# A change to a kernel

A Trainium2 kernel in raw Bass. Each change is traced through the code before it is run; then its result is given, and at the end why.

## The inputs

From the reference program:

~~~python
kernel_name = 'mk_prb_d2_jaxref_r8_9ec310'
~~~

The reference program's inputs, by name, type and shape:

~~~text
L0_attn_x: float32 [2, 1024, 128]
L0_attn_wq: float32 [128, 128]
L0_attn_wk: float32 [128, 128]
L0_attn_wv: float32 [128, 128]
L0_attn_wgq: float32 [128, 64]
L0_attn_wgk: float32 [128, 64]
L0_attn_wgv: float32 [128, 64]
L0_attn_r_out_w: float32 [64, 128]
L0_attn_gate_local_w: float32 [16, 8]
L0_attn_gate_remote_w: float32 [16, 8]
L0_attn_w_out: float32 [128, 128]
L0_ffn_wg: float32 [128, 8]
L0_ffn_w1: float32 [8, 128, 512]
L0_ffn_b1: float32 [8, 512]
L0_ffn_w2: float32 [8, 512, 128]
L0_ffn_b2: float32 [8, 128]
L1_attn_Wq: float32 [128, 128]
L1_attn_bq: float32 [128]
L1_attn_Wk: float32 [128, 128]
L1_attn_bk: float32 [128]
L1_attn_Wv: float32 [128, 128]
L1_attn_bv: float32 [128]
L1_attn_Wo: float32 [128, 128]
L1_attn_bo: float32 [128]
L1_ffn_Wgate: float32 [128, 8]
L1_ffn_bgate: float32 [8]
L1_ffn_W1: float32 [8, 128, 256]
L1_ffn_b1: float32 [8, 256]
L1_ffn_W2: float32 [8, 128, 256]
L1_ffn_b2: float32 [8, 256]
L1_ffn_Wg: float32 [8, 256, 256]
L1_ffn_bg: float32 [8, 256]
L1_ffn_Wl: float32 [8, 256, 256]
L1_ffn_bl: float32 [8, 256]
L1_ffn_W3: float32 [8, 256, 128]
L1_ffn_b3: float32 [8, 128]
~~~

## The kernel

This version passes the check below. Parts that the changes do not touch are left out, as marked.

~~~python
from contextlib import ExitStack
import numpy as np
import concourse.bass as bass
from concourse import mybir
F32 = mybir.dt.float32
BF16 = mybir.dt.bfloat16
I32 = mybir.dt.int32
U32 = mybir.dt.uint32
ALU = mybir.AluOpType
ACT = mybir.ActivationFunctionType
X = mybir.AxisListType.X
P = 128
B, S = 2, 1024
N = B * S
T = N // P
E = 8
WIN = 32
NLAT = 64
CH = 256
NCH = S // CH
NC = B * NCH
NB = CH // WIN
NP2 = NB // 2
UL, UG = NP2, CH // P
U = UL + UG
NU = NC * U
HD = 8
HG = 4
LH = 8
# ... lines 30 to 36 stand in the diff
NEG = -1e30
F0 = 512
CAP = N // E
J0 = E * CAP // P
F1 = 256
J1 = 2 * N // P + E - 1
W12, WGL, W3 = 2 * F1, 4 * F1, 2 * P
# ... lines 44 to 50 stand in the diff
at = 128 * len(WEIGHTS)
for name, width in (("wgq", 64), ("wgk", 64), ("wgv", 64), ("wg", 8), ("Wgate", 8), ("glw", 1), ("grw", 1), ("bq", 1)):
    COL[name] = at
    at += width
NW = at
CF = {}
at = 0
for name, width in (("ident", 128), ("heads", 128), ("heads_hgd", 128), ("mine", 4), ("mine_u", 4), ("gk_head", 8), ("rep8", 8), ("rep4", 4), ("rep2", 2), ("later", 64), ("head", P // 8), ("iota_e", 8), ("iota_j", J1),
                    ("trash0", J0), ("trash1", J1), ("reset", 128), ("thresholds", 16), ("thresholds_one", E), ("row_high", 1), ("row_low", T), ("part", 1)):
    CF[name] = at
    at += width
NCF = at
CB = {}
at = 0
for name, width in (("before", 128), ("not_after", 128), ("ones", 128), ("iota", 128), ("spread", 128), ("local", 512), ("first", 512)):
    CB[name] = at
    at += width
NCB = at
def constants():
    p = np.arange(P)
    f = {"ident": np.eye(P), "heads": p[:, None] // HD == p[None] // HD}
    c = np.arange(P)
    head_of = 4 * (c // 8 % 4) + c // 32
    f["heads_hgd"] = p[:, None] // HD == head_of[None]
    f["mine"] = (p[:, None] // HD % 4 == np.arange(4)[None]) / np.sqrt(np.float32(HD))
    f["mine_u"] = p[:, None] // 32 == np.arange(4)[None]
    f["gk_head"] = (p[:, None] // HD == np.arange(LH)[None]) * (NLAT / S / np.sqrt(np.float32(HD)))
    for r in (8, 4, 2):
        f[f"rep{r}"] = (p[:, None] // (P // r) == np.arange(r)[None]) * (NLAT / S)
    f["later"] = np.where(np.arange(64)[None] > p[:, None] - 64, NEG, 0)
    f["head"] = p[:, None] // HD == np.arange(P // HD)[None]
    f["iota_e"] = np.broadcast_to(np.arange(E), (P, E))
    f["iota_j"] = np.broadcast_to(np.arange(J1), (P, J1))
    f["trash0"] = N + P * np.arange(J0)[None] + p[:, None]
    f["trash1"] = 1 + 2 * N + P * np.arange(J1)[None] + p[:, None]
    f["reset"] = np.broadcast_to(np.arange(P) % T != 0, (P, P))
    f["thresholds"] = np.broadcast_to(P * np.arange(16), (P, 16))
    f["thresholds_one"] = np.ones((P, E))
    n = np.arange(2 * T)[None]
    f["row_high"] = 1 + p[:, None]
    f["row_low"] = np.broadcast_to(n[:, 0:T], (P, T))
    f["part"] = p[:, None]
    b = {"before": p[:, None] < p[None], "not_after": np.where(p[:, None] < p[None], 0, -1), "ones": np.ones((P, P)), "iota": np.broadcast_to(p, (P, P))}
    i = p[:, None] % WIN
    b["spread"] = p[:, None] == p[None] % WIN
    j = np.arange(64)[None]
    local = (j > i) & (j <= i + WIN)
    b["local"] = np.where(np.tile(local, (1, 8)), 0, NEG)
    b["first"] = np.where(np.tile(np.concatenate([local & (j >= WIN), local], 1), (1, 4)), 0, NEG)
    cf, cb = np.zeros((P, NCF), np.float32), np.zeros((P, NCB), mybir.dt.np(BF16))
    for src, dst, cols in ((f, cf, CF), (b, cb, CB)):
        for k, v in src.items():
            dst[:, cols[k]:cols[k] + v.shape[1]] = v
    return cf, cb
class Steps:
    def __init__(self, eng, sem):
        self.eng, self.sem, self.n, self.base = eng, sem, 0, 0
    def __call__(self, ins):
        self.mark(ins)
        self.wait()
    def mark(self, ins):
        ins.then_inc(self.sem, 1)
        self.n += 1
    def wait(self, back=0):
        self.eng.wait_ge(self.sem, self.base + (self.n - back))
def tile_turns(eng, step):
    for i in range(J1 + 4):
        step(0, i, True)
def expert_reader(eng, te):
    loaded = {}
    def expert_of(q, k):
        key = (id(q), k)
        if key not in loaded:
            loaded[key] = (q, eng.value_load(te[0:1, bass.ds(4 * q + k, 1)], min_val=0, max_val=E - 1))
        return loaded[key][1]
    return expert_of
def program(nc, ins, out):
    ctx = ExitStack()
    def sb(name, shape, dt=F32):
        return ctx.enter_context(nc.sbuf_tensor(name, shape, dt))
# ... lines 131 to 137 left out
    with ctx:
# ... lines 139 to 235 left out
        s_to, s_kneg, s_qneg, s_ids, s_gated, s_added = (sem(n) for n in ("scatter_rows", "k_clipped", "q_clipped", "parts_in_slots", "y0_gated", "y0_added"))
# ... lines 237 to 249 left out
        s_att, s_attT, s_near, s_rrem, s_remt, s_remT, s_rem, s_mixr, s_mix, s_proj, s_x1 = (sem(n) for n in (
# ... lines 251 to 351 left out
        def _(pool):
# ... lines 353 to 420 left out
            def add_rows(n, i):
# ... lines 422 to 425 left out
                pool.wait_ge(s_x1, n - 1)
                pool.tensor_tensor(x[:, tiles_, :], x[:, tiles_, :], xn[:, tiles_, :], ALU.add).then_inc(s_added, 1)
            windows(0)
            split_heads(0)
            for n in range(NC):
# ... lines 431 to 436 left out
                if n in (BACK, BACK + 1):
                    for i in range(2 * (n - BACK), 2 * (n - BACK) + 2):
                        add_rows(n, i)
                if n == FFN0_AFTER - 1:
# ... lines 441 to 444 left out
                if n == FFN0_AFTER:
# ... lines 446 to 514 left out
        def _(act):
# ... lines 516 to 616 left out
            for n in range(NC):
# ... lines 618 to 652 left out
                if n == FFN0_AFTER:
# ... lines 654 to 725 left out
        def _(pe):
# ... lines 727 to 787 left out
            def queries(n):
                if n:
                    pe.wait_ge(s_vd, 2 * n)
                if n == FFN0_AFTER + 2:
# ... lines 792 to 887 left out
            def experts():
                g = U * (FFN0_AFTER + 1)
# ... lines 890 to 892 left out
                for e in range(E):
                    pe.wait_ge(s_we[e % NWE], 32 * (e // NWE + 1))
                    pe.wait_ge(s_xgT, e + 1)
                    for f in range(4):
                        if e == 0 and f < 2:
                            pe.wait_ge(s_exp, g - 1 + f)
                        if e == 0 and f >= 2:
                            pe.wait_ge(s_or, UG * FFN0_AFTER + f - 1)
# ... lines 901 to 908 left out
                    else:
                        pe.wait_ge(s_vd, 2 * FFN0_AFTER + 4)
                        pe.wait_ge(s_x1, FFN0_AFTER)
# ... lines 912 to 942 left out
            for n in range(NC):
                more = n + 1 < NC
                g = U * n
                if n != FFN0_AFTER + 1:
# ... lines 947 to 952 left out
                if n >= 2:
                    pe.wait_ge(s_x1, n - 1)
# ... lines 955 to 963 left out
                if n and n != FFN0_AFTER + 1:
# ... lines 965 to 1007 left out
                if n == 1:
                    pe.wait_ge(s_x1, 1)
                    inverse()
                if n == FFN0_AFTER:
# ... lines 1012 to 1020 left out
            pe.wait_ge(s_x1, NC - 1)
# ... lines 1022 to 1125 left out
        def _(dve):
# ... lines 1127 to 1268 left out
                dve.tensor_copy(lg[:].rearrange("p t e -> p (t e)"), bank[5][:, 0:T * E]).then_inc(s_lgread, 1)
                dve.wait_ge(s_lgread, 1)
                best(m1, id1, oh)
                tt(ta[:], lg[:], over_e(m1[:]), ALU.subtract)
                dve.sem_inc(s_gin, 1)
                count(oh)
            def place():
                dve.wait_ge(s_gexp, 1)
                reduce(esum[:], tb[:], ALU.add)
                own(dve.reciprocal(gate[:], esum[:]))
                own_position(oh, own_pos[:])
                ts(keep[:], own_pos[:], float(CAP), ALU.is_lt)
                tt(gate[:], gate[:], keep[:], ALU.mult)
                stt(slot[:, 0, :], id1[:], float(CAP), own_pos[:], ALU.mult, ALU.add)
                ts(keep[:], keep[:], float(-2 * N), ALU.mult, float(2 * N), ALU.add)
                tt(slot[:, 0, :], slot[:, 0, :], keep[:], ALU.add)
            dve.wait_ge(s_zero, 7)
            att = att_flat.rearrange("p (g d) -> p g d", d=HD)
            def sums(n):
                b, at = n // NCH, n % NCH
                src = xnT[:, b, WIN + CH * at:WIN + CH * at + CH].rearrange("p (n k) -> p n k", k=S // NLAT)
                own(dve.tensor_reduce(sumT[:, b, 16 * at:16 * at + 16], src, X, ALU.add))
                reps = REPS[at]
                if n:
                    dve.wait_ge(s_k, n + 1)
                dve.tensor_copy(sumR[:].rearrange("p (r n) -> p r n", r=reps),
                                sumT[:, b, 0:P // reps].unsqueeze(1).broadcast_to([P, reps, P // reps])).then_inc(s_sum, 1)
            def shift(g):
                n, u = divmod(g, U)
                parts, each = (8, 64) if u < UL else (LH, P // REPS[n % NCH])
                s3 = bank[g % 2][:, 0:parts * each].rearrange("p (b j) -> p b j", j=each)
                dve.wait_ge(s_S, g + 1)
                dve.tensor_reduce(rmax[:, g % 2, :], s3, X, ALU.max).then_inc(s_max, 1)
                dve.wait_ge(s_max, g + 1)
                if g >= 2:
                    dve.wait_ge(s_tr, g - 1)
                dve.tensor_tensor(shifted[:, g % 2, 0:parts * each].rearrange("p (b j) -> p b j", j=each), s3,
                                  rmax[:, g % 2, :].unsqueeze(2).broadcast_to([P, parts, each]), ALU.subtract).then_inc(s_sub, 1)
            def local_out(n):
                dve.wait_ge(s_ol, UL * n + UL)
                own(dve.reciprocal(rsum[:], oall[:, :, 32]))
                for hh in range(HG):
                    rows = slice(32 * hh, 32 * hh + 32)
                    last = dve.tensor_tensor(att[rows], oall[rows, :, HD * hh:HD * hh + HD], rsum[rows].unsqueeze(2).broadcast_to([32, NB * 4, HD]), ALU.mult)
                last.then_inc(s_att, 1)
                dve.wait_ge(s_att, n + 1)
                dve.transpose(attT_flat, att_flat).then_inc(s_attT, 1)
            def remote_out(n, t):
                g, reps = U * n + UL + t, REPS[n % NCH]
                dve.wait_ge(s_pv, g + 1)
                o = bank[4 + g % 2][:, 0:P * LH // reps].rearrange("p (g x) -> p g x", x=P)[:, :, 0:9 * reps].rearrange("p g (r o) -> p g r o", o=9)
                if n or t:
                    dve.wait_ge(s_or, UG * n + t)
                dve.reciprocal(rrem[:].rearrange("p (g r) -> p g r", r=reps), o[:, :, :, HD]).then_inc(s_rrem, 1)
                dve.wait_ge(s_rrem, UG * n + t + 1)
                if t == 0 and n:
                    dve.wait_ge(s_remt, n)
                to = remn[:].rearrange("p (h s d) -> p h s d", s=4, d=HD)[:, :, 2 * t:2 * t + 2, :].rearrange("p h g d -> p g h d")
                sums_ = rrem[:].rearrange("p (g h) -> p g h", g=2)
                for a in range(2):
                    if reps == 8:
                        v_ = o[:, 0, 4 * a:4 * a + 4, 0:HD]
                    elif reps == 4:
                        v_ = o[:, a, :, 0:HD]
                    else:
                        v_ = o[:, 2 * a:2 * a + 2, :, 0:HD]
                    to_, s_ = to[:, a], sums_[:, a]
                    if reps == 2:
                        to_, s_ = to_.rearrange("p (g r) d -> p g r d", r=2), s_.rearrange("p (g r) -> p g r", r=2)
                    last = dve.tensor_tensor(to_, v_, s_.unsqueeze(len(v_.shape) - 1).broadcast_to(list(v_.shape)), ALU.mult)
                last.then_inc(s_or, 1)
            def near_part(n):
                dve.wait_ge(s_attT, n + 1)
                dve.wait_ge(s_tg, n + 1)
                dve.scalar_tensor_tensor(near[:], tg[:, n % 2, 0, :], 1.0, attT_flat, ALU.add, ALU.mult).then_inc(s_near, 1)
            def mixed(n):
                dve.wait_ge(s_rem, n + 1)
                dve.scalar_tensor_tensor(mix[:], tg[:, n % 2, 1, :], 1.0, bank[7][:, 0:CH], ALU.add, ALU.mult).then_inc(s_mixr, 1)
                dve.wait_ge(s_mixr, n + 1)
                dve.wait_ge(s_near, n + 1)
                dve.tensor_tensor(mix[:], mix[:], near[:], ALU.add).then_inc(s_mix, 1)
            def onto_stream(n):
                dve.wait_ge(s_proj, n + 1)
                if n >= BACK:
                    dve.wait_ge(s_added, 4)
                xs = x[:, 2 * n:2 * n + 2, :]
                dve.tensor_tensor(xs, xs, bank[7][:, 0:CH].rearrange("p (t d) -> p t d", d=P), ALU.add).then_inc(s_x1, 1)
            def experts():
                for j in range(J0):
                    e, s = divmod(j, 2)
                    dve.wait_ge(s_y, j + 1)
                    dve.tensor_tensor(rows0[:, j, :], bank[6 + s][:, 0:P], b2e[:, e % NWE, :], ALU.add).then_inc(s_ysb, 1)
            dve.wait_ge(s_xTs, 4)
            sums(0)
            shift(0)
            shift(1)
            for n in range(NC):
                more = n + 1 < NC
                g = U * n
                if n == FFN0_AFTER + 1:
                    remote_out(n - 1, 0)
                    remote_out(n - 1, 1)
                    experts()
                shift(g + 2)
                if n == 0:
                    choose_expert()
                elif n != FFN0_AFTER + 1:
                    remote_out(n - 1, 0)
                shift(g + 3)
                if n and n != FFN0_AFTER + 1:
                    remote_out(n - 1, 1)
                if n == 1:
                    one_hot_slots(5)
                shift(g + 4)
                if n:
                    near_part(n - 1)
                else:
                    positions()
                if n == 1:
                    one_hot_slots(10, 5)
                shift(g + 5)
                if n:
                    mixed(n - 1)
                else:
                    place()
                if n == 1:
                    one_hot_slots(T, 10)
                if n == BACK + 1:
                    spread(slice(0, 8))
                if n == NC - 1:
                    dve.wait_ge(s_x1, NC - 2)
                    statistics(range(8, 12))
                    spread(slice(8, 12))
                if more:
                    shift(g + 6)
                    sums(n + 1)
                if n == 0:
                    slot_factors(0, T, J0)
                if more:
                    shift(g + 7)
                if n:
                    onto_stream(n - 1)
                if n == BACK:
                    dve.wait_ge(s_added, 2)
                    statistics(range(0, 8))
                if n == 1:
                    invert()
                local_out(n)
            dve.wait_ge(s_x1, NC - 1)
            statistics(range(12, 14))
            remote_out(NC - 1, 0)
            remote_out(NC - 1, 1)
            first, rest = slice(0, 8), slice(8, 16)
            dve.wait_ge(s_lg, 2)
            read_logits(first, bank[6])
            dve.wait_ge(s_lgread, 2)
            near_part(NC - 1)
            best(m1, id1, oh, first)
            mixed(NC - 1)
            onto_stream(NC - 1)
            dve.wait_ge(s_x1, NC)
            statistics(range(14, 16))
            spread(slice(12, 16))
            for t in (12, 14):
                last = dve.tensor_scalar(xn[:, t, :], x[:, t, :], mv[:, t, 0:1], rstd[:, t:t + 1], ALU.subtract, ALU.mult)
            last.then_inc(s_xn, 1)
            second_best(first)
            dve.wait_ge(s_lg, 3)
            read_logits(rest, bank[5])
            dve.wait_ge(s_lgread, 3)
            best(m1, id1, oh, rest)
            second_best(rest)
            own(dve.tensor_tensor(chosen_bf[:].rearrange("p e t -> p t e"), oh, oh2, ALU.add))
            own(dve.tensor_tensor_scan(upto_bf[:].rearrange("p e t -> p (e t)"), c("reset", P),
                                       chosen_bf[:].rearrange("p e t -> p (e t)"), 0.0, ALU.mult, ALU.add))
            dve.sem_inc(s_cnt, 1)
            tt(e21[:], m2[:], m1[:], ALU.subtract)
            dve.sem_inc(s_gin, 1)
            dve.wait_ge(s_pos, 2)
            tt(over[:], bank[7][:, P:P + E].unsqueeze(2).broadcast_to([P, E, 16]), c("thresholds", 16).unsqueeze(1).broadcast_to([P, E, 16]), ALU.is_gt)
            reduce(tiles[:], over[:], ALU.add)
            own(dve.tensor_tensor_scan(tiles_end[:], c("thresholds_one", E), tiles[:], 0.0, ALU.mult, ALU.add))
            tt(base[:], tiles_end[:], tiles[:], ALU.subtract)
            stt(pos[:], base[:].unsqueeze(2).broadcast_to([P, E, T]), float(P), bank[7][:, 0:P].rearrange("p (e t) -> p e t", t=T), ALU.mult, ALU.add)
            tt(placed[:], ohs[:], pos[:].rearrange("p e t -> p t e").unsqueeze(1).broadcast_to([P, 2, T, E]), ALU.mult)
            shape = [P, J1, E - 1]
            tt(passed[:], c("iota_j", J1).unsqueeze(2).broadcast_to(shape), tiles_end[:, 0:E - 1].unsqueeze(1).broadcast_to(shape), ALU.is_ge)
            reduce(te_f[:], passed[:], ALU.add)
            dve.tensor_copy(te[:], te_f[:]).then_inc(s_te, 1)
            reduce(slot[:], placed[:], ALU.add)
            slot_factors(1, 2 * T, J1)
            tokens_at_slots()
            sources()
            def query_sum(i):
                dve.wait_ge(s_qe, i + 1)
                q_ = qf[:, 512 * i:512 * i + 512]
                dve.tensor_tensor(q_, q_, qe[:, 512 * i:512 * i + 512], ALU.add).then_inc(s_qf, 1)
            for b_ in range(B):
                sums_ = bank[2 + b_]
                dve.wait_ge(s_kvsum, 8 * b_ + 8)
                own(dve.tensor_copy(ksum[:, b_:b_ + 1], sums_[:, P:P + 1]))
                stt(kvx[:, b_, 0:P], rows1[:, P:2 * P], ksum[:, b_:b_ + 1], sums_[:, 0:P], ALU.mult, ALU.add)
                own.mark(dve.tensor_tensor(kvx[:, b_, 0:P], kvx[:, b_, 0:P], c("heads", P), ALU.mult))
                own(dve.tensor_scalar(kvx[:, b_, P:], c("head", NH), ksum[:, b_:b_ + 1], None, ALU.mult))
                dve.sem_inc(s_kvx, 1)
                if b_ == 0:
                    query_sum(0)
            targets()
            def normalised(j):
                dve.wait_ge(s_num, j + 1)
                num = num_bank[:, 0:2 * (P + NH)].rearrange("p (t c) -> p t c", t=2)
                ts(den[:].rearrange("p (t h) -> p t h", t=2), num[:, :, P:], 1e-6, ALU.max)
                own(dve.reciprocal(rden[:], den[:]))
                if j:
                    dve.wait_ge(s_aTt, j)
                for t in range(2):
                    last = dve.tensor_tensor(at1[:, P * t:P * t + P].rearrange("p (h d) -> p h d", d=HD),
                                             num[:, t, 0:P].rearrange("p (h d) -> p h d", d=HD),
                                             rden[:, NH * t:NH * t + NH].unsqueeze(2).broadcast_to([P, NH, HD]), ALU.mult)
                last.then_inc(s_at, 1)
            def attention_added(j):
                dve.wait_ge(s_o1, j + 1)
                xs = x[:, 2 * j:2 * j + 2, :]
                dve.tensor_tensor(xs, xs, mix_bank[:, 2 * P:].rearrange("p (t d) -> p t d", d=P), ALU.add).then_inc(s_x2, 1)
            dve.wait_ge(s_b3, 16 * E)
            dve.wait_ge(s_bcol, 1)
            expert_of = expert_reader(dve, te)
# ... lines 1496 to 1577 left out
~~~

## The check

Each version is built for the chip and then run in the instruction-level simulator with its race detector on. The run must end, and the outputs must be finite and agree with the reference within bounds. A version can fail by a data race, a semaphore race, a deadlock, NaN or inf, wrong values, a read of memory that it has not written, or a refusal by the build. The simulator fills memory that was never written with NaN and refuses most reads of bytes that still belong to an earlier tile.

## Change 1, to the kernel above

~~~diff
--- before.py
+++ after.py
@@ -30,7 +30,7 @@
 REPS = (8, 4, 2, 2)
 NQ = N // 512
 NPAIR = T // 2
-BACK = 5
+BACK = 4
 WARM = {"values": 3, "start": 8, "turn_x": 2}
 NH = P // HD
 VW = HD + 1
@@ -44,7 +44,7 @@
 BIAS1 = 4 * F1 + P
 WS = W3
 NBC = 4 * F1 // P
-FFN0_AFTER = 3
+FFN0_AFTER = 2
 NWE = 3
 WEIGHTS = ["wq", "wk", "wv", "wout", "rout", "Wq", "Wk", "Wv", "Wo"]
 COL = {name: 128 * i for i, name in enumerate(WEIGHTS)}
~~~

### Trace

1. The diff has two hunks.
 - Hunk 1: `BACK` goes from 5 to 4. It moves `add_rows` on Pool, the `s_added` wait in `onto_stream`, `statistics(range(0, 8))` and `spread(slice(0, 8))`. Buffers `x` and `xn`; semaphores `s_x1`, `s_added`.
 - Hunk 2: `FFN0_AFTER` goes from 3 to 2. It moves the first expert layer on Pool, ACT, PE and DVE. Banks 6 and 7, `rows0`; semaphores `s_exp`, `s_or`, `s_vd`, `s_x1`, `s_y`.

2. Constants: `NCH` = 4, `NC` = 8, `UL` = 4, `UG` = 2, `U` = 6, `T` = 16. A chunk n covers tiles 2n and 2n+1 of `x`, from `xs = x[:, 2 * n:2 * n + 2, :]`.

3. Hunk 2, PE expert waits. `g = U * (FFN0_AFTER + 1)` = 18. `pe.wait_ge(s_exp, g - 1 + f)` asks 17 and 18, which are units of chunk 2 and do not run past it. `pe.wait_ge(s_or, UG * FFN0_AFTER + f - 1)` asks 5 and 6. DVE at n = 3 runs `remote_out(n - 1, 0)` and `remote_out(n - 1, 1)` before `experts()`, and these bring `s_or` to 2·2+1 = 5 and then 6. Those printed counts move together with the constant.

4. Does `pe.wait_ge(s_x1, FFN0_AFTER)` = 2 form a cycle? The second increment is `onto_stream(1)`, late in DVE's n = 2, ahead of the DVE experts at n = 3. DVE reaches it without `experts()`. No cycle shows in the printed lines.

5. Does the earlier start overtake the inverse permutation? PE runs `inverse()` at n = 1 after `s_x1` ≥ 1, and DVE runs `invert()` at n = 1 after `onto_stream(0)`. Pool's block is now `n == FFN0_AFTER - 1`, that is 1 instead of 2, so Pool meets it in the very iteration that makes the slots. Its waits (lines 441 to 444), and whether Pool work for chunk 2 stands before or after it, are left out. This stays open and cannot carry a verdict.

6. Hunk 1: which tiles does each `add_rows` call touch? The definition of `tiles_` is left out, but two uses fix it. The calls have i = 0..3 over 16 tiles, and DVE at `n == BACK` does `dve.wait_ge(s_added, 2)` before `statistics(range(0, 8))`. Two adds therefore finish tiles 0..7, so i = 0 and i = 1 together cover those eight, four per call in the natural split.

7. Old values, for the rule. Pool at n = 5 waits `s_x1` ≥ 4, so chunks 0..3 are on the stream, tiles 0..7: exactly what i = 0, 1 rewrite. At n = 6 it waits for 5, so chunk 4 (tiles 8, 9) is in; chunks 5 and up are held by `if n >= BACK: dve.wait_ge(s_added, 4)`. Every chunk is ordered on one side or the other.

8. New values. Pool at n = 4 calls `add_rows(4, 0)` and `add_rows(4, 1)`, with `pool.wait_ge(s_x1, n - 1)` = 3. Three increments mean chunks 0, 1, 2, tiles 0..5. The two calls rewrite tiles 0..7, including tiles 6 and 7 of chunk 3.

9. Who else writes tiles 6 and 7? DVE at n = 4 runs `onto_stream(3)`: `xs = x[:, 6:8, :]`, read and written, adding `bank[7]`. Its guard is `if n >= BACK`, 3 >= 4, false, so it waits only `s_proj` ≥ 4. Its increment is the fourth of `s_x1`, and Pool asked for three.

10. Could another edge order the pair? On DVE `wait_ge(s_added, 2)` stands after `onto_stream(n - 1)`, too late. In the other direction Pool's wait is satisfied by `onto_stream(2)` at DVE's n = 3. The engines have independent instruction streams that only semaphores order, as the Trainium skill's architecture page states. Lines 422 to 425 may hold further waits for gathered or gated rows, but no printed line ties them to chunk 3's projection. Both operations read, add and write the same bytes of `x`, so an overlap can also lose one addition.

11. Pool at n = 5: `add_rows(5, 2)` and `(5, 3)` wait for 4 and take tiles 8..15. `onto_stream(4)` has 4 >= 4 and waits for `s_added` 4, so those tiles are safe. `s_added` = 4 needs only `s_x1` = 4 from `onto_stream(3)`, so this wait does not close a printed cycle. The hole is chunk 3 alone: 2·(`BACK` − 1) tiles are secured and eight are needed, giving six.

12. Weighing: the printed expert waits on PE scale with `FFN0_AFTER`; the early Pool block at n = 1 is an undecided risk of a hang. The shown fault is Pool's add over tiles 6 and 7 unordered with DVE's `onto_stream(3)`. The race detector is forecast to report it, ahead of any wrong values.

Verdict before the run: it fails with a data race (chance of passing: 6 in 100).

### Result

The version failed with a data race.

~~~text
RaceCondition: Single-core race (core 0)
READ(x) without proper synchronization with prior op WRITE(x) which is Pool instruction #141, but this READ is only synchronized with Pool instructions through #137.
Prior Instruction I-1233 :  PL TensorTensor wait:S[x_added]>=3 out=[dt.float32@x_set+512:[[2048, 128], [1, 512]]] in=[dt.float32@x_set+512:[[2048, 128], [1, 512]], dt.float32@xn_set+512:[[2048, 128], [1, 512]]] op=AluOpType.add  update:S[y0_added]++1
Current Instruction I-7949 : DVE TensorTensor wait:S[projected]>=4 out=[dt.float32@x_set+768:[[2048, 128], [1, 256]]] in=[dt.float32@x_set+768:[[2048, 128], [1, 256]], dt.float32@bank7_set:[[512, 128], [1, 256]]] op=AluOpType.add  update:S[x_added]++1
~~~

## Trying a fix

Step 9 found it: Pool I-1233, `x_added` >= 3, writes `x` 512..1023, tiles 4..7; DVE I-7949 reads 768..1023, tiles 6 and 7. `onto_stream(3)` needs two `s_added` counts; `statistics(range(0, 8))` then needs its fourth `s_x1`. A Pool wait for four likely risks a cycle.

~~~diff
--- before.py
+++ after.py
@@ -1350,6 +1350,6 @@
             def onto_stream(n):
                 dve.wait_ge(s_proj, n + 1)
-                if n >= BACK:
-                    dve.wait_ge(s_added, 4)
+                if n >= BACK - 1:
+                    dve.wait_ge(s_added, 4 if n >= BACK else 2)
                 xs = x[:, 2 * n:2 * n + 2, :]
                 dve.tensor_tensor(xs, xs, bank[7][:, 0:CH].rearrange("p (t d) -> p t d", d=P), ALU.add).then_inc(s_x1, 1)
@@ -1411,4 +1411,5 @@
                 if n == BACK:
                     dve.wait_ge(s_added, 2)
+                    dve.wait_ge(s_x1, n)
                     statistics(range(0, 8))
                 if n == 1:
~~~

Both Pool adds now finish before `onto_stream(3)` touches tiles 6 and 7. They need only three `s_x1` counts, so no printed cycle arises. At `n == BACK` the added wait asks four, already issued, and orders `statistics` behind DVE's own write, which Pool's older wait had covered. The remaining risk is a later race or deadlock in left-out lines that depend on the earlier expert layer, hidden so far because the run stopped here. Chance of passing: 72 in 100.

The patched version passed the check.

The run confirms that the two hunks of the patch together pass, with both new constants kept; the patched version was not run on a chip, and neither hunk of the patch was tested alone. The patch cures the fault. It gives up `onto_stream(3)` starting before Pool's first two adds end. A wait for four `s_x1` in `add_rows` is another place to mend; the cycle feared there is a guess at left-out lines.

## Why change 1 failed

Rule, from the message and the Trainium skill's architecture page: when two engines access the same bytes and at least one writes them, semaphores must order the two accesses. With `BACK` = 5, Pool's wait for four `s_x1` put `onto_stream(3)` first, and `s_added` 2 then also told DVE that chunk 3 was in. In the failing version no printed line gives that same-engine edge before `statistics(range(0, 8))` either; the body of `statistics` is left out, and no run shows this reported.

The result on a chip could be wrong: both instructions read, add and write the same bytes, so an overlap can lose an addition (not run).

The trace in hindsight. The forecast before the first run was right. Steps 8 and 9 decided it and hold; the message confirms the tiles inferred in step 6 from left-out `tiles_` (512 / 128 = 4 per call), and that lines 422 to 425, left open in step 10, hold no saving wait. The trace omitted one edge: DVE writes chunk 3 in `onto_stream(3)` and then runs `statistics(range(0, 8))`, with no printed wait on `s_x1` between them. Step 5's possible hang rested on left-out lines 441 to 444. The patched version leaves `FFN0_AFTER` at 2 and passes in the simulator, so no such hang occurs there.

To carry over. When a constant that sets an iteration also sets a wait count, compare the tiles that the count secures with the tiles that the moved call rewrites. For each tile left over, the other engine must wait until the call is done, or the count must rise. Then recheck later same-engine reads that had been ordered only through the other engine's semaphore.
